# A change to a kernel

A Trainium2 kernel in raw Bass. Each change is traced through the code before it is run; then its result is given, and at the end why.

## The inputs

From the reference program:

~~~python
kernel_name = 'mk_vit_tower_d1_tok_img768_r4_ff21cc'
~~~

The reference program's inputs, by name, type and shape:

~~~text
x: float32 [32, 3, 96, 96]
L0_tok_ln_weight: float32 [3840]
L0_tok_ln_bias: float32 [3840]
L0_tok_proj_weight: float32 [192, 3840]
L0_tok_proj_bias: float32 [192]
L0_attn_time_decay: float32 [192]
L0_attn_time_first: float32 [192]
L0_attn_mix_k: float32 [192]
L0_attn_mix_v: float32 [192]
L0_attn_mix_r: float32 [192]
L0_attn_Wk: float32 [192, 192]
L0_attn_Wv: float32 [192, 192]
L0_attn_Wr: float32 [192, 192]
L0_attn_Wo: float32 [192, 192]
L0_ffn_gate_weight: float32 [16, 192]
L0_ffn_Wg: float32 [16, 768, 192]
L0_ffn_Wu: float32 [16, 768, 192]
L0_ffn_Wd: float32 [16, 192, 768]
L0_ffn_Ws_g: float32 [384, 192]
L0_ffn_Ws_u: float32 [384, 192]
L0_ffn_Ws_d: float32 [192, 384]
~~~

## The kernel

This version passes the check below. Parts that the changes do not touch are left out, as marked.

~~~python
import concourse.bass as bass
from concourse import mybir
from contextlib import ExitStack
B, CH, HW, PATCH = 32, 3, 96, 16
SEG = (HW // PATCH) ** 2
T = B * SEG
C = 192
CB = C - 128
PD = PATCH * PATCH * 5 * CH
WIN = CH * ((PATCH + 2) ** 2 - 4)
KC = 120
NJ = WIN // KC
NT = T // 128
NS = T // SEG + T // SEG // 2
SA = B
HT = T // 2
E, TOPK = 16, 2
CAP = -(-T // E * TOPK)
HC = CAP // 2
F = 4 * C
# ... lines 21 to 23 left out
XSC = 256.0
WSC = 2048.0
XH = 4 * 128 + 2 * E
FD = FM * C
WE = 2 * F + F + FD
WX = 2 * (2 * F + FD) + 2 * F
RING = 4
ROUNDS = 15
LN_EPS = 1e-5
NEG = -1e38
def vit_tower_kernel(nc, xwin, wshift, kconst, proj_b, chan, wattn, gate_t, wshared, wexp_gu, wexp_d, wexp_last, out):
    fp32 = mybir.dt.float32
    f16 = mybir.dt.float16
# ... lines 37 to 41 left out
    AX = mybir.AxisListType
    ds = bass.ds
    ctx = ExitStack()
    with ctx:
        def sb(name, shape, dt=fp32):
            return ctx.enter_context(nc.sbuf_tensor(name, shape, dt))
        def sem(name):
            return ctx.enter_context(nc.semaphore(name))
# ... lines 50 to 55 left out
        Xq = R2[0:KC, 0:2 * T].rearrange("p (b t) -> p b t", b=2)
        sqs = R2[0:KC, 2 * T:3 * T]
        o_lb = 3 * T
        lbp = R2[0:KC, o_lb:o_lb + 10 * C].rearrange("p (b s c) -> p b s c", b=2, s=5)
        lbs = R2[0:KC, o_lb + 10 * C:o_lb + 15 * C].rearrange("p (s c) -> p s c", s=5)
        KCN = sb("KCN", [KC, NJ, 11])
        ones = sb("ones", [128, 128])
        pbr = sb("pbr", [1, C])
        csum = sb("csum", [128, 2, C])
        st = sb("st", [128, 8, NT])
        nmu, ex2, musq, rstd0, rstd1, rstd2, half = (st[:, k, :] for k in range(7))
        bst = sb("bst", [128, NT, 6])
        bag = sb("bag", [128, NT, 2])
        h = sb("h", [128, NT, C])
        xn = sb("xn", [128, NT, C])
        XW = sb("XW", [128, NT * XH // 2], i32)
        Wc = XW[0:KC, 0:NJ * (C + 1)].bitcast(fp32).rearrange("p (j c) -> p j c", j=NJ)
        xr = XW[:].bitcast(f16).rearrange("p (i c) -> p i c", i=NT)
        ident = sb("ident", [128, 128])
        ident16 = sb("ident16", [128, 128], f16)
# ... lines 76 to 81 stand in the diff
        WGs = sb("WGs", [128, 2, E])
        WGh = sb("WGh", [128, 3, E], f16)
        WS = sb("WS", [128, 2 * (2 * FS + FSM * C) + 2 * FS], f16)
        ring = sb("ring", [128, RING, WX], f16)
        def slot(R, k):
            return R[:, k * SL:(k + 1) * SL].rearrange("p (s t) -> p s t", s=NS)
        def flat(R, k, n=NS * SEG):
            return R[:, k * SL:k * SL + n]
        xt, dx = flat(R2, 0), flat(R2, 1)
        xm = [flat(R2, 2 + m) for m in range(3)]
        kp, mm, cc, aa, bb, vv, bv, er = (slot(R1, k) for k in range(8))
        rf = ring[:].rearrange("p r w -> p (r w)").bitcast(fp32)
        num, den, e1, e2, nn, wp = (slot(rf, k) for k in range(6))
        tt = cc
        yy = flat(R1, 0)
        yA, yB = yy[:, 0:T], yy[:, T:T + HT]
        yv = yy.rearrange("p (s t) -> p s t", s=NS)
        xt2 = R2[:, 0:2 * T].bitcast(f16).rearrange("p (k t) -> p k t", k=4)
        o_fs = 2 * T
# ... lines 101 to 118 left out
        abT = R1[0:HC, o[0]:o[0] + 256].bitcast(f16).rearrange("p (d h q) -> p d h q", d=2, h=2)
# ... lines 120 to 122 left out
        A0 = R1[0:HC, o[0]:o[0] + 1024].bitcast(f16).rearrange("p (g q) -> p g q", g=16)
        o[0] += 1024
        B1 = R1[0:HC, o[0]:o[0] + 2304].bitcast(f16).rearrange("p (g q) -> p g q", g=16)
        o[0] += 2304
        Ld = carve(E * 18)
        L1 = carve(18)
        Lr = carve(HC)
        o_ex = o[0]
        yo = R1[0:HC, o[0]:o[0] + 4 * C].rearrange("p (b h c) -> p b h c", b=2, h=2)
        o[0] += 4 * C
        xg = R1[0:HC, o[0]:o[0] + 4 * XH].bitcast(f16).rearrange("p (b h c) -> p b h c", b=4, h=2)
        o[0] += 4 * XH
        xgi = xg.bitcast(i32)
        xgT = R1[:, o[0]:o[0] + 4 * CAP].bitcast(f16).rearrange("p (b k t) -> p b k t", b=2, k=4)
# ... lines 137 to 139 left out
        assert o[0] <= NJ * T + NJ * 5 * C
        o_hot = 2 * T + 3 * FSM * 384
        sg = R2[:, o_hot:o_hot + FM * CAP].rearrange("p (m t) -> p m t", m=FM)
        hf = R2[:, o_hot + FM * CAP:o_hot + 2 * FM * CAP].rearrange("p (m t) -> p m t", m=FM)
        hT = R2[:, 0:2 * FM * CAP].bitcast(f16).rearrange("p (b x m t) -> p b x m t", b=2, x=2, m=FM)
        assert o_hot + 2 * FM * CAP <= 5 * SL
        small = sb("small", [128, 40])
        cands = sb("cands", [128, 2, 4], i32)
        flip = sb("flip", [128, 1], i32)
        trial = sb("trial", [128, ROUNDS + 1, 4], i32)
        cnt = sb("cnt", [128, 3], bf16)
# ... lines 151 to 158 stand in the diff
        rmask = sb("rmask", [128, E, 2])
        idx = sb("idx", [HC, 2 * E], u32)
        ps = ctx.enter_context(nc.psum_tensor("ps", [128, 8, 512], fp32))
# ... lines 162 to 171 left out
        s_lo = {x: sem(f"s_lo{x}") for x in "GDR"}
        s_shi = sem("s_shi")
        s_slo = sem("s_slo")
        s_xhi = sem("s_xhi")
        s_xlo2 = sem("s_xlo2")
        s_scl = sem("s_scl")
        s_tt = sem("s_tt")
        s_num = sem("s_num")
        s_nn = sem("s_nn")
# ... lines 181 to 187 stand in the diff
        s_xlo = sem("s_xlo")
        s_gwh = sem("s_gwh")
        s_hs = sem("s_hs")
# ... lines 191 to 193 left out
        s_const = sem("s_const")
# ... lines 195 to 204 left out
        s_b = sem("s_b")
        s_var = [sem(f"s_var{k}") for k in range(3)]
        s_rs = [sem(f"s_rs{k}") for k in range(3)]
        s_pl = sem("s_pl")
        s_xn = [sem(f"s_xn{k}") for k in range(2)]
        s_tp = [sem(f"s_tp{k}") for k in range(2)]
        s_xt = [sem(f"s_xt{k}") for k in range(2)]
        s_mix = sem("s_mix")
        s_w = sem("s_w")
        s_pad = sem("s_pad")
        s_proj = sem("s_proj")
        s_ev = sem("s_ev")
# ... lines 217 to 219 left out
        s_y = sem("s_y")
        s_at = sem("s_at")
# ... lines 222 to 251 left out
        def split_hi(a, w, to, f, d, c0=0, c1=None):
            c1 = 2 * f + d if c1 is None else c1
            return a.activation(to[:, c0:c1], w[:, c0:c1], ACT.Copy, scale=WSC)
        def split_hi_last(a, w, to, f, d, u):
            n, p = 2 * f + d, 64 * u
            return a.activation(to[p:p + 64, 2 * n + f * u:2 * n + f * u + f], w[p:p + 64, n:n + f], ACT.Copy, scale=WSC)
        def split_lo(v, w, to, f, d, c0=0, c1=None):
            n = 2 * f + d
            c1 = n if c1 is None else c1
            return v.scalar_tensor_tensor(to[:, n + c0:n + c1], w[:, c0:c1], WSC, to[:, c0:c1], ALU.mult, ALU.subtract)
        def split_lo_last(v, w, to, f, d, u):
            n, p, q = 2 * f + d, 64 * u, 64 - 64 * u
            c = 2 * n + f * u
            return v.scalar_tensor_tensor(to[q:q + 64, c:c + f], w[p:p + 64, n:n + f], WSC, to[p:p + 64, c:c + f],
                                          ALU.mult, ALU.subtract)
        shared_work = [("hidden", c) for c in range(3)]
        for n in range(1, 4):
            shared_work += [("hidden", 3 * n)] * (n < 3) + [("out", 3 * n - 3 + k) for k in range(3)]
            shared_work += [("hidden", 3 * n + k) for k in (1, 2)] * (n < 3)
        parts = {"R": (2 * F + FD, WE), "G": (0, 2 * F), "D": (2 * F, 2 * F + FD)}
# ... lines 272 to 284 stand in the diff
                              ALU.mult).then_inc(s_a1[k], 1)
        @block.sync
        def _(sp):
            sp.dma_start(KCN[:], kconst).then_inc(s_kc, 16)
            sp.dma_start(chn[:], chan).then_inc(s_ch, 16)
# ... lines 290 to 295 left out
            sp.wait_ge(s_y, 3)
# ... lines 297 to 303 left out
            sp.dma_start(xrows.rearrange("(i p) c -> p i c", p=128), XW[:].rearrange("p (i c) -> p i c", i=NT)).then_inc(s_rowd, 16)
# ... lines 305 to 309 left out
            with sp.Fori(1, E // 2) as pair:
                for b in range(2):
                    for x, (c0, c1) in parts.items():
                        sp.wait_ge(s_lo[x], pair * 2 + (b - 1))
                        sp.dma_start(raw[:, b, c0:c1], wpair[x][ds(pair, 1), b].rearrange("a p w -> p (a w)")).then_inc(s_raw[x][b], 16)
        @block.gpsimd
        def _(pool):
            g = nc.gpsimd
            g.memset(half, -0.5)
# ... lines 319 to 362 stand in the diff
            last.then_inc(s_const, 1)
            for j in range(NJ):
                pool.wait_ge(s_lbp, j + 1)
                if j == 0:
                    g.tensor_copy(lbs, lbp[:, 0]).then_inc(s_lb, 1)
                else:
                    pool.wait_ge(s_lb, j)
# ... lines 370 to 379 stand in the diff
                    for w in range(3):
                        for s in range(8):
                            last = g.tensor_copy(GZ[:, w, s, :].rearrange("p (e q) -> p e q", e=E)[:, :, s], WGh[:, w, :])
                    last.then_inc(s_gz, 1)
                    for n, k_ in enumerate(second):
                        q, s0, s1 = groups[k_]
                        fl, cur, prev = views(s0, s1)
                        pool.wait_ge(s_ev, 8 + 2 * k_)
                        pool.wait_ge(s_exp, 4 * n + 4)
# ... lines 389 to 407 stand in the diff
                        g.tensor_tensor(xm[2][:, c0:c1], xm[2][:, c0:c1], xt[:, c0:c1], ALU.add).then_inc(s_mixr, 1)
            for i in range(NT):
                pool.wait_ge(s_xhi, i + 1)
                pool.wait_ge(s_xn[1], i + 1)
                g.tensor_tensor(xr[:, i, 256 + C:512], xn[:, i, 128:C], xr[:, i, C:256], ALU.subtract).then_inc(s_xlo2, 1)
            def first_lo(x):
                pool.wait_ge(s_hi[x], 1)
                w, to, n = raw[:, 0, :], ring[:, 0, :], 2 * F + FD
                if x == "R":
                    for u in range(2):
                        p, q, c = 64 * u, 64 - 64 * u, 2 * n + F * u
                        if u:
                            pool.wait_ge(s_cross, 1)
                        last = g.tensor_tensor(to[q:q + 64, c:c + F], w[p:p + 64, n:n + F], to[p:p + 64, c:c + F],
                                               ALU.subtract)
                        if u == 0:
                            last.then_inc(s_cross, 1)
                else:
                    c0, c1 = parts[x]
                    last = g.tensor_tensor(to[:, n + c0:n + c1], w[:, c0:c1], to[:, c0:c1], ALU.subtract)
# ... lines 428 to 444 stand in the diff
                if e >= 4:
                    pool.wait_ge(s_yo, e - 3)
                for hh in range(2):
                    g.indirect_dma_start(xgi[:, e % 4, hh, :], None, xrows,
                                         bass.IndirectOffsetOnAxis(idx[:, 2 * e + hh:2 * e + hh + 1], 0)).then_inc(s_xg[e % 4], 16)
            def scatter(e):
# ... lines 451 to 454 left out
                for hh in range(2):
                    g.indirect_dma_start(out, bass.IndirectOffsetOnAxis(idx[:, 2 * e + hh:2 * e + hh + 1], 0),
                                         yo[:, e % 2, hh, :], None, compute_op=ALU.add).then_inc(s_add[hh], 16)
# ... lines 458 to 460 left out
            for e in range(E):
                for q in range(2):
                    pool.wait_ge(s_hhi, 2 * e + q + 1)
                    g.tensor_tensor(hT[:, e % 2, 1, 3 * q:3 * q + 3, :], hf[:, 3 * q:3 * q + 3, :],
                                    hT[:, e % 2, 0, 3 * q:3 * q + 3, :], ALU.subtract).then_inc(s_h, 1)
# ... lines 466 to 473 left out
        def _(act):
# ... lines 475 to 489 left out
            a.activation(wdec[:], chn[:, :, 3], ACT.Exp).then_inc(s_w, 1)
            act.wait_ge(s_tp[0], 4)
            a.copy(xt[:, 0:512], ps[:, 0, :])
            a.copy(xt[0:64, T:T + 512], ps[0:64, 3, :])
            act.wait_ge(s_tp[0], 8)
# ... lines 495 to 497 left out
            act.wait_ge(s_tp[0], 9)
            a.copy(xt[:, 1024:T], ps[:, 2, 0:128]).then_inc(s_xt[0], 1)
            a.copy(xt[64:128, T + 448:T + HT], ps[0:64, 5, 0:128]).then_inc(s_xt[0], 1)
            act.wait_ge(s_mix, 5)
            for q, (c0, c1) in enumerate(((0, T), (T, T + HT))):
                a.activation(xm[2][:, c0:c1], dx[:, c0:c1], ACT.Copy, scale=mix1[:, q, 2:3]).then_inc(s_mixp, 1)
            act.wait_ge(s_pad, 4)
            def region(n):
                return ps[:, n % 8, 0:288].rearrange("p (s t) -> p s t", t=SEG)
            def keys_or_values(x, n0):
                for n in range(n0, n0 + 6):
                    q = n % 6
                    act.wait_ge(s_proj, n + 1)
                    a.copy(x[:, 8 * q:8 * q + 8, 1:SEG + 1], region(n)).then_inc(s_ev, 1)
            def exponentials(k_):
                q, s0, s1 = groups[k_]
                for k, x in enumerate((aa, bb, e1, e2)):
                    act.wait_ge(s_arg, 4 * k_ + k + 1)
                    a.activation(x[:, s0:s1, 1:], x[:, s0:s1, 1:], ACT.Exp).then_inc(s_exp, 1)
            keys_or_values(kp, 0)
# ... lines 518 to 539 stand in the diff
                last = split_hi_last(a, raw[:, 1, :], WS, FS, FSM * C, u)
            last.then_inc(s_shi, 1)
            def first_hi(x):
# ... lines 543 to 549 stand in the diff
                        last = a.copy(ring[p:p + 64, 0, 2 * n + F * u:2 * n + F * u + F], raw[p:p + 64, 0, n:n + F])
# ... lines 551 to 557 stand in the diff
            a.activation(scores, ps[:, 7, 0:NT * E].rearrange("p (i e) -> p i e", i=NT), ACT.Exp,
                         scale=-1.0 / (XSC * WSC)).then_inc(s_est, 1)
            for c in range(3 * FSM):
# ... lines 561 to 564 left out
                a.activation(sgs[:, m, :], ps[:, 2 * (c % 2), 0:384], ACT.Silu, scale=1.0 / (XSC * WSC)).then_inc(s_ssg, 1)
                act.wait_ge(s_hs, c + 1)
                if n and m == 0:
                    act.wait_ge(s_dn, 3 * n)
# ... lines 569 to 576 stand in the diff
                split_hi(a, raw[:, 1, :], ring[:, 1, :], F, FD, *parts[x]).then_inc(s_hi[x], 1)
            split_hi_last(a, raw[:, 1, :], ring[:, 1, :], F, FD, 0)
            split_hi_last(a, raw[:, 1, :], ring[:, 1, :], F, FD, 1).then_inc(s_hi["R"], 1)
            act.wait_ge(s_xgt, 1)
            xg_out(0)
            def gates(g4, k):
                e = g4 * 4 + k
                b = k % 2
                static = isinstance(g4, int)
                ahead = not (static and e + 2 >= E)
                landed = 8 * (e - k) + 16 * (k // 2) + 32
                to = ring[:, (k + 2) % RING, :]
                for q in range(2):
                    act.wait_ge(s_eg, 2 * e + q + 1)
                    a.activation(sg[:, 3 * q:3 * q + 3, :], ps[:, q, 0:3 * CAP].rearrange("p (m t) -> p m t", m=3),
                                 ACT.Silu, scale=1.0 / (XSC * WSC)).then_inc(s_sg, 1)
                    if q == 0:
                        if ahead:
                            act.wait_ge(s_raw["R"][b], landed)
                            split_hi_last(a, raw[:, b, :], to, F, FD, 0)
# ... lines 597 to 599 left out
                    a.copy(hT[:, b, 0, 3 * q:3 * q + 3, :], hf[:, 3 * q:3 * q + 3, :]).then_inc(s_hhi, 1)
                    if q == 0 and ahead:
                        split_hi_last(a, raw[:, b, :], to, F, FD, 1).then_inc(s_hi["R"], 1)
# ... lines 603 to 605 left out
                if ahead:
                    for x in "GD":
                        act.wait_ge(s_raw[x][b], landed)
                        split_hi(a, raw[:, b, :], to, F, FD, *parts[x]).then_inc(s_hi[x], 1)
# ... lines 610 to 617 left out
        def _(dve):
# ... lines 619 to 621 left out
            for j in range(NJ):
                dve.wait_ge(s_ws[j], 16)
                v.tensor_scalar(Wc[:, j, 0:C], Ws[:, j, 0, :], KCN[:, j, 0:1], None, ALU.mult).then_inc(s_acc, 1)
                for s in range(1, 5):
                    dve.wait_ge(s_acc, 4 * j + s)
                    v.scalar_tensor_tensor(Wc[:, j, 0:C], Ws[:, j, s, :], KCN[:, j, s:s + 1], Wc[:, j, 0:C],
                                           ALU.mult, ALU.add).then_inc(s_acc if s < 4 else s_wc, 1)
# ... lines 629 to 631 left out
                else:
                    dve.wait_ge(s_sq, j)
                    v.scalar_tensor_tensor(sqs, Xq[:, j % 2, :], KCN[:, j, 10:11], sqs, ALU.mult,
# ... lines 635 to 641 stand in the diff
            v.tensor_scalar(nmu[:, 8:9], ps[:, 4, C:C + 1], -1.0 / PD, None, ALU.mult).then_inc(s_b, 1)
            v.tensor_copy(csum[:, 0, :], ps[:, 5, 0:C]).then_inc(s_b, 1)
            dve.wait_ge(s_b, 2)
            v.tensor_tensor(musq, nmu, nmu, ALU.mult).then_inc(s_b, 1)
            for i in range(NT):
                b, c = tokcol(i)
                if i == 5:
                    dve.wait_ge(s_tok, 2)
                    dve.wait_ge(s_b, 3)
                    v.scalar_tensor_tensor(ex2, ps[:, 6, 0:NT], 1.0 / PD, musq, ALU.mult, ALU.subtract).then_inc(s_var[0], 1)
                v.scalar_tensor_tensor(h[:, i, :], csum[:, 0, :], nmu[:, i:i + 1], ps[:, b, c:c + C],
                                       ALU.mult, ALU.add).then_inc(s_b, 1)
# ... lines 654 to 682 stand in the diff
            v.tensor_copy(WGh[:, 0, :], WGs[:, 0, :])
            v.tensor_copy(WGh[0:64, 2, :], WGs[0:64, 1, :]).then_inc(s_mix, 1)
            dve.wait_ge(s_mix, 1)
# ... lines 686 to 691 stand in the diff
            v.tensor_tensor(dx[:, T + 1:], xt[:, T + 1:], xt[:, T:NS * SEG - 1], ALU.subtract).then_inc(s_mix, 1)
            dve.wait_ge(s_mix, 4)
            v.tensor_copy(dx.rearrange("p (s t) -> p s t", t=SEG)[:, :, 0],
                          xt.rearrange("p (s t) -> p s t", t=SEG)[:, :, 0]).then_inc(s_mix, 1)
            dve.wait_ge(s_mix, 5)
            for m in range(2):
                for q, (c0, c1) in enumerate(((0, T), (T, T + HT))):
                    v.scalar_tensor_tensor(xm[m][:, c0:c1], dx[:, c0:c1], mix1[:, q, m:m + 1], xt[:, c0:c1],
                                           ALU.mult, ALU.add).then_inc(s_mix, 1)
            u = [0]
            def step(ins):
                u[0] += 1
                ins.then_inc(s_v, 1)
                dve.wait_ge(s_v, u[0])
            dve.wait_ge(s_pad, 4)
            for n, (q, s0, s1) in enumerate(groups):
                fl, cur, prev = views(s0, s1)
                dve.wait_ge(s_ev, 2 * n + 2)
                step(v.tensor_tensor_scan(fl(mm), fl(wp), fl(kp), NEG, ALU.add, ALU.max))
                v.scalar_tensor_tensor(cur(cc), prev(mm), wp[:, s0, 1:2], cur(kp), ALU.add, ALU.subtract)
                step(v.scalar_tensor_tensor(cur(nn), cur(kp), chn[:, q, 4:5], prev(mm), ALU.add, ALU.subtract))
                v.tensor_scalar(cur(aa), cur(cc), 0.0, None, ALU.min).then_inc(s_arg, 1)
                v.tensor_scalar(cur(bb), cur(cc), -1.0, 0.0, ALU.mult, ALU.min).then_inc(s_arg, 1)
                v.tensor_scalar(cur(e1), cur(nn), -1.0, 0.0, ALU.mult, ALU.min).then_inc(s_arg, 1)
                v.tensor_scalar(cur(e2), cur(nn), 0.0, None, ALU.min).then_inc(s_arg, 1)
            for n, k_ in enumerate(second):
                q, s0, s1 = groups[k_]
                fl, cur, prev = views(s0, s1)
                dve.wait_ge(s_ev, 8 + 2 * k_)
                dve.wait_ge(s_exp, 4 * n + 2)
                v.tensor_tensor(cur(bv), cur(bb), cur(vv), ALU.mult).then_inc(s_v, 1)
                step(v.tensor_tensor_scan(fl(den), fl(aa), fl(bb), 0.0, ALU.mult, ALU.add))
                u[0] += 1
                dve.wait_ge(s_v, u[0])
                v.tensor_tensor_scan(fl(num), fl(aa), fl(bv), 0.0, ALU.mult, ALU.add).then_inc(s_num, 1)
# ... lines 727 to 754 stand in the diff
                last = split_lo_last(v, raw[:, 1, :], WS, FS, FSM * C, u)
            last.then_inc(s_slo, 1)
            def expert_lo(x, e, slot_, b):
                dve.wait_ge(s_hi[x], e + 1)
                if x == "R":
                    split_lo_last(v, raw[:, b, :], ring[:, slot_, :], F, FD, 0)
                    last = split_lo_last(v, raw[:, b, :], ring[:, slot_, :], F, FD, 1)
                else:
                    last = split_lo(v, raw[:, b, :], ring[:, slot_, :], F, FD, *parts[x])
                last.then_inc(s_lo[x], 1)
            r = [0]
            def rs(ins):
                r[0] += 1
                ins.then_inc(s_r, 1)
                dve.wait_ge(s_r, r[0])
# ... lines 770 to 776 stand in the diff
                for c, to in enumerate((scr, gt, eq)):
                    last = v.tensor_scalar(to, sc, cands[:, b % 2, c + 1:c + 2].bitcast(fp32), None, ALU.is_ge, ALU.add,
                                           accum_out=cnt[:, c:c + 1])
                last.then_inc(s_cnt, 1)
            def decide(b):
                dve.wait_ge(s_tot, b + 1)
                rs(v.tensor_scalar(small[:, 4:7], ps[:, 7, 256:259], CAP - 0.5, None, ALU.is_ge, ALU.add,
                                   accum_out=small[:, 7:8]))
                rs(v.tensor_scalar(flip[:], small[:, 7:8], float(1 << (2 * (ROUNDS - 1 - b))), None, ALU.mult))
                rs(v.scalar_tensor_tensor(cands[:, (b + 1) % 2, :], trial[:, b + 1, :], flip[:, 0:1],
                                          cands[:, b % 2, 0:1].to_broadcast([128, 4]), ALU.bitwise_xor, ALU.bitwise_xor))
# ... lines 788 to 794 left out
            def shared_out(i):
                dve.wait_ge(s_dn, i + 1)
                v.scalar_tensor_tensor(h[:, i, :], ps[:, 4 + i % 2, 0:C], 1.0 / (XSC * WSC), h[:, i, :],
                                       ALU.mult, ALU.add).then_inc(s_ysh, 1)
            def rank_above():
                thr = cands[:, ROUNDS % 2, 0:1].bitcast(fp32)
                v.tensor_scalar(gt, sc, thr, None, ALU.is_gt, ALU.add, accum_out=cnt[:, 0:1])
                v.tensor_scalar(eq, sc, thr, None, ALU.is_equal, ALU.add, accum_out=cnt[:, 1:2]).then_inc(s_cnt, 1)
# ... lines 803 to 813 left out
            def place():
# ... lines 815 to 817 left out
                rs(v.tensor_scalar(ai, slt, 1.0 / 18, -9.5 / 18, ALU.mult, ALU.add))
                rs(v.tensor_copy(af, ai))
                v.scalar_tensor_tensor(bf, af, -18.0, slt, ALU.mult, ALU.add).then_inc(s_cnt, 1)
            count(0)
            for b, (kind, i) in enumerate(shared_work):
# ... lines 823 to 834 left out
                    shared_out(i)
                if b == 2:
                    dve.wait_ge(s_est, 1)
# ... lines 838 to 861 stand in the diff
            v.tensor_copy(idx[:], ps[0:HC, 7, 320:320 + 2 * E]).then_inc(s_idx, 1)
            def outputs(g4, k):
                e = g4 * 4 + k
                dve.wait_ge(s_ed, e + 1)
                if not (isinstance(g4, int) and e < 2):
                    dve.wait_ge(s_add[0], (e - 1) * 16)
                    dve.wait_ge(s_add[1], (e - 1) * 16)
                for hh in range(2):
                    last = v.tensor_scalar(yo[:, k % 2, hh, :], ps[0:HC, 5 + k % 2, 256 * hh:256 * hh + C],
                                           xg[:, k, hh, 512:XH].bitcast(fp32)[:, ds(e, 1)], 1.0 / (XSC * WSC),
                                           ALU.mult, ALU.mult)
                last.then_inc(s_yo, 1)
            def hidden(g4, k):
                e = g4 * 4 + k
                ahead = not (isinstance(g4, int) and e + 1 >= E)
                nxt = (e + 1, (k + 1) % RING, (k + 1) % 2)
                if ahead:
                    expert_lo("R", *nxt)
# ... lines 880 to 899 left out
        def _(pe):
# ... lines 901 to 924 left out
            for i in range(NT):
                if i == 0:
                    pe.wait_ge(s_const, 1)
                pe.wait_ge(s_xn[0], i + 1)
                t.transpose(ps[:, i // 4, 128 * (i % 4):128 * (i % 4) + 128], xn[:, i, 0:128], ident[:])
                last = t.transpose(ps[0:64, 3 + i // 4, 128 * (i % 4):128 * (i % 4) + 128], xn[:, i, 128:C], ident[:])
                last.then_inc(s_tp[0], 1)
            pe.wait_ge(s_wa, 16)
            pe.wait_ge(s_xt[0], 2)
            for n in range(18):
                m, q = n // 6, n % 6
                if n >= 8:
                    pe.wait_ge(s_ev, n - 7)
# ... lines 938 to 957 left out
            pe.wait_ge(s_ev, 18)
# ... lines 959 to 963 left out
            pe.wait_ge(s_y, 1)
            for i in range(whole):
                main_channels(i, True)
            pe.wait_ge(s_y, 2)
            for i in range(NT):
# ... lines 969 to 974 left out
                if i < whole:
                    last.then_inc(s_at, 1)
            pe.wait_ge(s_y, 3)
# ... lines 978 to 989 stand in the diff
            pe.wait_ge(s_xt2, 2)
            pe.wait_ge(s_gz, 1)
            terms = ((0, 0), (1, 0), (0, 2), (2, 1), (2, 3))
            for s in range(8):
                for x, (w, k) in enumerate(terms):
                    last = t.matmul(ps[:, 6, 0:CAP], GZ[:, w, s, :], xt2[:, k, CAP * s:CAP * s + CAP],
                                    start=(s == 0 and x == 0), stop=(s == 7 and x == 4))
            last.then_inc(s_sl, 1)
            for i in range(NT):
                for x, (w, k) in enumerate(terms):
                    last = t.matmul(ps[:, 7, E * i:E * i + E], xt2[:, k, 128 * i:128 * i + 128], WGh[:, w, :],
# ... lines 1001 to 1018 left out
            for b, (kind, i) in enumerate(shared_work):
# ... lines 1020 to 1029 left out
                else:
# ... lines 1031 to 1034 left out
                    for m in range(FSM):
                        for y, (x, w) in enumerate(((0, 0), (0, 1), (1, 0))):
# ... lines 1037 to 1045 left out
            pe.wait_ge(s_cnt, ROUNDS + 3)
            for d, x in enumerate((af, bf)):
                for hh in range(2):
# ... lines 1049 to 1062 stand in the diff
                for hh in range(2):
                    for x in range(4):
                        o_ = ps[:, 4, HC * x + HC // 2 * hh:HC * x + HC // 2 * hh + HC // 2]
                        last = t.transpose(o_.bitcast(f16), xg[:, k, hh, 128 * x:128 * x + 128], ident16[0:HC, 0:HC])
                last.then_inc(s_xgt, 1)
            def up(g4, k):
                e = g4 * 4 + k
                b = k % 2
                pe.wait_ge(s_lo["G"], e + 1)
                pe.wait_ge(s_lo["R"], e + 1)
                pe.wait_ge(s_xgs, e + 1)
                for q in range(2):
                    if not (isinstance(g4, int) and e == 0):
# ... lines 1076 to 1084 left out
            def down(g4, k):
                e = g4 * 4 + k
                pe.wait_ge(s_h, 2 * e + 2)
                pe.wait_ge(s_lo["D"], e + 1)
# ... lines 1089 to 1168 left out
~~~

## The check

Each version is built for the chip and then run in the instruction-level simulator with its race detector on. The run must end, and the outputs must be finite and agree with the reference within bounds. A version can fail by a data race, a semaphore race, a deadlock, NaN or inf, wrong values, a read of memory that it has not written, or a refusal by the build. The simulator fills memory that was never written with NaN and refuses most reads of bytes that still belong to an earlier tile.

## Change 1, to the kernel above

~~~diff
--- before.py
+++ after.py
@@ -76,6 +76,7 @@
         chn = sb("chn", [128, 2, 5])
         mix1 = sb("mix1", [128, 2, 3])
         wdec = sb("wdec", [128, 2])
+        early = sb("early", [128, 1])
         WA = sb("WA", [128, 8, C])
         WG = sb("WG", [128, 2, E])
         GZ = sb("GZ", [128, 3, 8, 128], f16)
@@ -151,8 +152,6 @@
         same = sb("same", [128, 128], bf16)
         before = sb("before", [128, 128], bf16)
         samef = sb("samef", [128, 2, 128])
-        iota8 = sb("iota8", [HC, 8], f16)
-        iota18 = sb("iota18", [HC, 18], f16)
         ids = sb("ids", [HC, 16], f16)
         emask = sb("emask", [128, E])
         amask = sb("amask", [128, 4])
@@ -181,7 +180,9 @@
         s_res = sem("s_res")
         s_bn = sem("s_bn")
         s_cross = sem("s_cross")
+        s_mask = sem("s_mask")
         s_ab = sem("s_ab")
+        s_a0 = sem("s_a0")
         s_a1 = [sem(f"s_a1{k}") for k in range(4)]
         s_b1 = sem("s_b1")
         s_xt2 = sem("s_xt2")
@@ -272,13 +273,15 @@
         def tokcol(i):
             return i // 2, 256 * (i % 2)
         wexp = {"G": wexp_gu, "D": wexp_d, "R": wexp_last}
+        ln_parts = ((0, 4), (4, NT))
         groups = ((0, 0, SA // 2), (0, SA // 2, SA), (1, SA, NS))
         second = (0, 2, 1)
+        def transposed_out(copy, j):
+            return copy(xt2[:, 2 * (j % 2):2 * (j % 2) + 2, 512 * (j // 2):512 * (j // 2) + 512],
+                        ps[:, j, :].bitcast(f16).rearrange("p (k t) -> p k t", k=2))
         def views(s0, s1):
             return (lambda x: x[:, s0:s1, :].rearrange("p s t -> p (s t)"), lambda x: x[:, s0:s1, 1:],
                     lambda x: x[:, s0:s1, 0:SEG])
-        def digits(d, k):
-            return abT[:, d, k // 2, :].rearrange("p (e s) -> p s e", e=E)[:, 4 * (k % 2):4 * (k % 2) + 4, :]
         def times_ids(eng, k):
             g4 = slice(4 * k, 4 * k + 4)
             eng.tensor_tensor(A1[:, g4, :], A0[:, g4, :], ids[:, g4].unsqueeze(2).to_broadcast([HC, 4, 128]),
@@ -319,44 +322,28 @@
             g.memset(ones[:], 1.0).then_inc(s_ones, 1)
             g.memset(ident[:], 1.0).then_inc(s_pl, 1)
             g.memset(samef[:], 1.0).then_inc(s_pl, 1)
-            g.memset(emask[:], 1.0).then_inc(s_pl, 1)
-            g.memset(rmask[:], 1.0).then_inc(s_pl, 1)
             g.memset(GZ[:], 0.0).then_inc(s_pl, 1)
-            pool.wait_ge(s_pl, 5)
+            pool.wait_ge(s_pl, 3)
             g.affine_select(out=ident[:], in_=ident[:], compare_op=ALU.is_equal, fill=0.0, base=0,
                             pattern=[[-1, 128]], channel_multiplier=1).then_inc(s_const, 1)
             sv = samef[:, 0, :].rearrange("p (e s) -> p e s", e=E)
             g.affine_select(out=sv, in_=sv, compare_op=ALU.is_ge, fill=0.0, base=0,
                             pattern=[[-8, E], [0, 8]], channel_multiplier=1).then_inc(s_pl, 1)
-            pool.wait_ge(s_pl, 6)
+            pool.wait_ge(s_pl, 4)
             g.affine_select(out=sv, in_=sv, compare_op=ALU.is_ge, fill=0.0, base=7,
                             pattern=[[8, E], [0, 8]], channel_multiplier=-1).then_inc(s_pl, 1)
-            pool.wait_ge(s_pl, 7)
+            pool.wait_ge(s_pl, 5)
             g.affine_select(out=samef[:, 1, :], in_=samef[:, 0, :], compare_op=ALU.is_gt, fill=0.0, base=0,
                             pattern=[[1, 128]], channel_multiplier=-1).then_inc(s_pl, 1)
-            pool.wait_ge(s_pl, 8)
+            pool.wait_ge(s_pl, 6)
             g.tensor_copy(same[:], samef[:, 0, :])
             pool.wait_ge(s_const, 1)
             g.tensor_copy(ident16[:], ident[:])
             g.tensor_copy(before[:], samef[:, 1, :]).then_inc(s_const, 1)
-            g.affine_select(out=emask[:], in_=emask[:], compare_op=ALU.is_ge, fill=0.0, base=0,
-                            pattern=[[-8, E]], channel_multiplier=1).then_inc(s_pl, 1)
-            pool.wait_ge(s_pl, 9)
-            g.affine_select(out=emask[:], in_=emask[:], compare_op=ALU.is_ge, fill=0.0, base=7,
-                            pattern=[[8, E]], channel_multiplier=-1).then_inc(s_const, 1)
-            g.affine_select(out=rmask[:], in_=rmask[:], compare_op=ALU.is_ge, fill=0.0, base=0,
-                            pattern=[[-8, E], [-4, 2]], channel_multiplier=1).then_inc(s_pl, 1)
-            pool.wait_ge(s_pl, 10)
-            g.affine_select(out=rmask[:], in_=rmask[:], compare_op=ALU.is_ge, fill=0.0, base=3,
-                            pattern=[[8, E], [4, 2]], channel_multiplier=-1).then_inc(s_const, 1)
-            g.iota(iota8[:], pattern=[[1, 8]], base=0, channel_multiplier=0,
-                   allow_small_or_imprecise_dtypes=True)
-            g.iota(iota18[:], pattern=[[1, 18]], base=1, channel_multiplier=0,
-                   allow_small_or_imprecise_dtypes=True)
             g.iota(ids[:].rearrange("p (h s) -> p h s", h=2), pattern=[[HC, 2], [CAP, 8]], base=0,
                    channel_multiplier=1, allow_small_or_imprecise_dtypes=True).then_inc(s_const, 1)
             g.memset(trial[:], 0).then_inc(s_const, 1)
-            pool.wait_ge(s_const, 6)
+            pool.wait_ge(s_const, 4)
             for b in range(ROUNDS):
                 for c in range(1, 4):
                     last = g.memset(trial[:, b, c:c + 1], c << (2 * (ROUNDS - 1 - b)))
@@ -370,10 +357,6 @@
                     g.tensor_tensor(lbs, lbs, lbp[:, j % 2], ALU.add).then_inc(s_lb, 1)
             g.memset(wp[:, :, 1:], 0.0)
             g.memset(wp[:, :, 0], NEG).then_inc(s_pad, 1)
-            pool.wait_ge(s_pad, 1)
-            pool.wait_ge(s_w, 1)
-            for q, (s0, s1) in enumerate(((0, SA), (SA, NS))):
-                g.tensor_scalar(wp[:, s0:s1, 1:], wp[:, s0:s1, 1:], wdec[:, q:q + 1], None, ALU.subtract).then_inc(s_pad, 1)
             for k, (v, r) in enumerate(((ex2, rstd0), (bag[:, :, 1], rstd1), (bag[:, :, 1], rstd2))):
                 if k == 2:
                     pool.wait_ge(s_gwh, 2)
@@ -389,19 +372,29 @@
                         g.tensor_tensor(cur(tt), cur(e2), cur(vv), ALU.mult).then_inc(s_tt, 1)
                         pool.wait_ge(s_num, n + 1)
                         g.tensor_tensor(cur(nn), cur(e1), prev(num), ALU.mult).then_inc(s_nn, 1)
-                        pool.wait_ge(s_nn, 2 * n + 1)
+                        pool.wait_ge(s_nn, 3 * n + 1)
                         pool.wait_ge(s_tt, n + 1)
                         g.tensor_tensor(cur(nn), cur(nn), cur(tt), ALU.add).then_inc(s_nn, 1)
-                pool.wait_ge(s_var[k], 1)
-                g.tensor_scalar(r, v, LN_EPS, 1.0 if k < 2 else XSC ** -2, ALU.add, ALU.mult).then_inc(s_pl, 1)
-                pool.wait_ge(s_pl, 11 + k)
-                g.tensor_tensor(r, r, half, ALU.pow).then_inc(s_rs[k], 1)
+                        pool.wait_ge(s_nn, 3 * n + 2)
+                        pool.wait_ge(s_ev, 14 + 2 * k_)
+                        g.tensor_tensor(cur(nn), cur(nn), cur(er), ALU.mult).then_inc(s_nn, 1)
+                for j, (i0, i1) in enumerate(ln_parts):
+                    pool.wait_ge(s_var[k], j + 1 if k else 1)
+                    g.tensor_scalar(r[:, i0:i1], v[:, i0:i1], LN_EPS, 1.0 if k < 2 else XSC ** -2, ALU.add,
+                                    ALU.mult).then_inc(s_pl, 1)
+                    pool.wait_ge(s_pl, 7 + 2 * k + j)
+                    g.tensor_tensor(r[:, i0:i1], r[:, i0:i1], half[:, i0:i1], ALU.pow).then_inc(s_rs[k], 1)
                 if k == 0:
                     g.memset(kp[:, :, 0], NEG)
                     g.memset(mm[:, :, 0], NEG)
                     for x in (vv, aa, bv, bb):
                         last = g.memset(x[:, :, 0], 0.0)
                     last.then_inc(s_pad, 1)
+                    pool.wait_ge(s_pad, 1)
+                    pool.wait_ge(s_w, 1)
+                    for q, (s0, s1) in enumerate(((0, SA), (SA, NS))):
+                        g.tensor_scalar(wp[:, s0:s1, 1:], wp[:, s0:s1, 1:], wdec[:, q:q + 1], None,
+                                        ALU.subtract).then_inc(s_pad, 1)
                 if k == 1:
                     for q, (c0, c1) in enumerate(((0, T), (T, T + HT))):
                         pool.wait_ge(s_mixp, q + 1)
@@ -428,17 +421,17 @@
                 last.then_inc(s_lo[x], 1)
                 if x == "R":
                     pool.wait_ge(s_lo[x], 1)
-            first_lo("G")
             for c in range(3 * FSM):
                 pool.wait_ge(s_hhi_s, c + 1)
                 m = c % FSM
                 g.tensor_tensor(hsT[:, 1, m, :], hsf[:, m, :], hsT[:, 0, m, :], ALU.subtract).then_inc(s_sh, 1)
             pool.wait_ge(s_sh, 3 * FSM)
             first_lo("R")
+            first_lo("G")
+            pool.wait_ge(s_a0, 1)
+            for k in range(1, 4):
+                times_ids(g, k)
             first_lo("D")
-            for k in range(1, 4):
-                pool.wait_ge(s_a1[k], 1)
-                times_ids(g, k)
             pool.wait_ge(s_idx, 1)
             pool.wait_ge(s_rowd, 16)
             def gather(e):
@@ -518,22 +511,21 @@
             exponentials(second[0])
             keys_or_values(vv, 6)
             exponentials(second[1])
+            exponentials(second[2])
             for n in range(12, 18):
                 q = n % 6
                 act.wait_ge(s_proj, n + 1)
-                a.activation(er[:, 8 * q:8 * q + 8, 1:SEG + 1], region(n), ACT.Exp, scale=-1.0).then_inc(s_ev, 1)
-            exponentials(second[2])
+                a.activation(er[:, 8 * q:8 * q + 8, 1:SEG + 1], region(n), ACT.Sigmoid).then_inc(s_ev, 1)
+            a.activation(early[:], chn[:, 0, 3:4], ACT.Exp)
             for i in range(NT):
                 act.wait_ge(s_xn[1], i + 1)
                 a.copy(xr[:, i, 0:C], xn[:, i, :])
                 a.copy(xr[:, i, C:256], xn[:, i, 128:C]).then_inc(s_xhi, 1)
-            for k in range(2):
-                act.wait_ge(s_tp[1], k + 1)
-                last = a.copy(xt2[:, k, 0:1024], ps[:, k, :].bitcast(f16))
-            act.wait_ge(s_tp[1], 4)
-            for k in range(4):
-                last = a.copy(xt2[:, k, 1024:T], ps[:, 4, 64 * k:64 * k + 64].bitcast(f16))
-            last.then_inc(s_xt[1], 1)
+            for j in (0, 2):
+                act.wait_ge(s_tp[1], 4 * (j // 2 + 1))
+                transposed_out(a.copy, j)
+            act.wait_ge(s_tp[1], NT)
+            a.copy(xt2[:, :, 1024:T], ps[:, 4, 0:256].bitcast(f16).rearrange("p (k t) -> p k t", k=4)).then_inc(s_xt[1], 1)
             act.wait_ge(s_rawS, 16)
             split_hi(a, raw[:, 1, :], WS, FS, FSM * C)
             for u in range(2):
@@ -543,7 +535,7 @@
                 c0, c1 = parts[x]
                 act.wait_ge(s_raw[x][0], 16)
                 a.activation(raw[:, 0, c0:c1], raw[:, 0, c0:c1], ACT.Copy, scale=WSC).then_inc(s_scl, 1)
-                act.wait_ge(s_scl, 1 + "GRD".index(x))
+                act.wait_ge(s_scl, 1 + "RGD".index(x))
                 if x == "R":
                     for u in range(2):
                         p, n = 64 * u, 2 * F + FD
@@ -551,7 +543,6 @@
                 else:
                     last = a.copy(ring[:, 0, c0:c1], raw[:, 0, c0:c1])
                 last.then_inc(s_hi[x], 1)
-            first_hi("G")
             act.wait_ge(s_sl, 1)
             a.activation(sc, ps[:, 6, 0:CAP], ACT.Exp, scale=-1.0 / (XSC * WSC)).then_inc(s_es, 1)
             act.wait_ge(s_st, 1)
@@ -569,8 +560,8 @@
                 a.copy(hsT[:, 0, m, :], hsf[:, m, :]).then_inc(s_hhi_s, 1)
             def xg_out(b):
                 a.copy(xgT[:, b, :, :], ps[:, 4, 0:2 * CAP].bitcast(f16).rearrange("p (k t) -> p k t", k=4)).then_inc(s_xgs, 1)
-            first_hi("R")
-            first_hi("D")
+            for x in "RGD":
+                first_hi(x)
             for x in "GDR":
                 act.wait_ge(s_raw[x][1], 16)
             for x in "GD":
@@ -635,7 +626,9 @@
                                            ALU.add).then_inc(s_sq, 1)
             v.memset(small[:], 0.0)
             dve.wait_ge(s_const, 1)
-            v.tensor_reduce(amask[:], ident[:].rearrange("p (q a) -> p a q", a=4), AX.X, ALU.add)
+            v.tensor_reduce(emask[:], ident[:].rearrange("p (a e) -> p e a", e=E), AX.X, ALU.add)
+            v.tensor_reduce(rmask[:], ident[:].rearrange("p (h a e) -> p e h a", h=2, a=4), AX.X, ALU.add)
+            v.tensor_reduce(amask[:], ident[:].rearrange("p (h a e) -> p a h e", h=2, a=4), AX.XY, ALU.add).then_inc(s_mask, 1)
             dve.wait_ge(s_tok, 1)
             v.tensor_scalar(nmu[:, 0:8].rearrange("p (a b) -> p a b", b=2),
                             ps[:, 0:4, :].rearrange("p a (b c) -> p a b c", b=2)[:, :, :, C], -1.0 / PD, None, ALU.mult)
@@ -654,29 +647,28 @@
             dve.wait_ge(s_tok, 3)
             v.tensor_copy(csum[:, 1, :], ps[:, 7, 0:C]).then_inc(s_b, 1)
             dve.wait_ge(s_b, 4 + NT)
-            dve.wait_ge(s_rs[0], 1)
-            for i in range(NT):
-                v.scalar_tensor_tensor(h[:, i, :], h[:, i, :], rstd0[:, i:i + 1], csum[:, 1, :],
-                                       ALU.mult, ALU.add).then_inc(s_b, 1)
             def tile_stats(k, i):
                 v.bn_stats(bst[:, i, :], h[:, i, :]).then_inc(s_bn, 1)
-            def aggregate(k):
-                for i in range(NT):
+            def aggregate(k, i0, i1):
+                for i in range(i0, i1):
                     dve.wait_ge(s_bn, NT * (k - 1) + i + 1)
                     last = v.bn_aggr(bag[:, i, :], bst[:, i, :])
                 last.then_inc(s_var[k], 1)
-            def normalise(k, r):
-                dve.wait_ge(s_rs[k], 1)
-                dve.wait_ge(s_var[k], 1)
-                for i in range(NT):
-                    last = v.tensor_scalar(xn[:, i, 0:C], h[:, i, :], bag[:, i, 0:1], r[:, i:i + 1],
-                                           ALU.subtract, ALU.mult)
-                    last.then_inc(s_xn[k - 1], 1)
-            for i in range(NT):
-                dve.wait_ge(s_b, 5 + NT + i)
-                tile_stats(1, i)
-            aggregate(1)
-            normalise(1, rstd1)
+            def normalise(k, r, j):
+                dve.wait_ge(s_rs[k], j + 1)
+                dve.wait_ge(s_var[k], j + 1)
+                for i in range(*ln_parts[j]):
+                    v.tensor_scalar(xn[:, i, 0:C], h[:, i, :], bag[:, i, 0:1], r[:, i:i + 1],
+                                    ALU.subtract, ALU.mult).then_inc(s_xn[k - 1], 1)
+            for j, (i0, i1) in enumerate(ln_parts):
+                dve.wait_ge(s_rs[0], j + 1)
+                for i in range(i0, i1):
+                    v.scalar_tensor_tensor(h[:, i, :], h[:, i, :], rstd0[:, i:i + 1], csum[:, 1, :],
+                                           ALU.mult, ALU.add).then_inc(s_b, 1)
+                for i in range(i0, i1):
+                    dve.wait_ge(s_b, 5 + NT + i)
+                    tile_stats(1, i)
+                aggregate(1, i0, i1)
             dve.wait_ge(s_wg, 16)
             v.tensor_scalar(WGs[:], WG[:], WSC, None, ALU.mult).then_inc(s_gwh, 1)
             dve.wait_ge(s_gwh, 1)
@@ -686,6 +678,8 @@
             v.tensor_tensor(WGh[:, 1, :], WGs[:, 0, :], WGh[:, 0, :], ALU.subtract)
             v.tensor_tensor(WGh[64:128, 2, :], WGs[0:64, 1, :], WGh[0:64, 2, :], ALU.subtract).then_inc(s_gwh, 1)
             v.tensor_scalar(mix1[:], chn[:, :, 0:3], -1.0, None, ALU.add).then_inc(s_mix, 1)
+            for j in range(2):
+                normalise(1, rstd1, j)
             dve.wait_ge(s_xt[0], 1)
             v.tensor_tensor(dx[:, 1:T], xt[:, 1:T], xt[:, 0:T - 1], ALU.subtract).then_inc(s_mix, 1)
             dve.wait_ge(s_xt[0], 2)
@@ -727,28 +721,33 @@
                 dve.wait_ge(s_exp, 4 * n + 4)
                 step(v.tensor_tensor(cur(bb), cur(e1), prev(den), ALU.mult))
                 step(v.tensor_tensor(cur(bb), cur(bb), cur(e2), ALU.add))
-                dve.wait_ge(s_ev, 14 + 2 * k_)
-                step(v.scalar_tensor_tensor(cur(bb), cur(er), 1.0, cur(bb), ALU.add, ALU.mult))
-                step(v.reciprocal(cur(bb), cur(bb)))
-                dve.wait_ge(s_nn, 2 * n + 2)
-                v.tensor_tensor(yv[:, s0:s1, :], cur(nn), cur(bb), ALU.mult).then_inc(s_y, 1)
-            for i in range(NT):
-                dve.wait_ge(s_at, min(NT, i // 2 * 2 + 2))
-                v.tensor_tensor(h[:, i, :], h[:, i, :], ps[:, i // 2, 256 * (i % 2):256 * (i % 2) + C],
-                                ALU.add).then_inc(s_res, 1)
-                if i:
-                    dve.wait_ge(s_res, i)
-                    tile_stats(2, i - 1)
-            dve.wait_ge(s_res, NT)
-            tile_stats(2, NT - 1)
-            aggregate(2)
-            normalise(2, rstd2)
-            for i in range(NT):
-                dve.wait_ge(s_xhi, i + 1)
-                v.tensor_tensor(xr[:, i, 256:256 + C], xn[:, i, :], xr[:, i, 0:C], ALU.subtract).then_inc(s_xlo, 1)
-            for k in range(2, 4):
-                dve.wait_ge(s_tp[1], k + 1)
-                v.tensor_copy(xt2[:, k, 0:1024], ps[:, k, :].bitcast(f16)).then_inc(s_xt2, 1)
+                sm = (s0 + s1) // 2
+                x, y, xy = bb[:, s0:sm, 1:], bb[:, sm:s1, 1:], mm[:, s0:sm, 1:]
+                step(v.tensor_tensor(xy, x, y, ALU.mult))
+                step(v.reciprocal(xy, xy))
+                v.tensor_tensor(aa[:, s0:sm, 1:], xy, y, ALU.mult)
+                step(v.tensor_tensor(aa[:, sm:s1, 1:], xy, x, ALU.mult))
+                dve.wait_ge(s_nn, 3 * n + 3)
+                v.tensor_tensor(yv[:, s0:s1, :], cur(nn), cur(aa), ALU.mult).then_inc(s_y, 1)
+            for i0, i1 in ln_parts:
+                for i in range(i0, i1):
+                    dve.wait_ge(s_at, min(NT, i // 2 * 2 + 2))
+                    v.tensor_tensor(h[:, i, :], h[:, i, :], ps[:, i // 2, 256 * (i % 2):256 * (i % 2) + C],
+                                    ALU.add).then_inc(s_res, 1)
+                    if i > i0:
+                        dve.wait_ge(s_res, i)
+                        tile_stats(2, i - 1)
+                dve.wait_ge(s_res, i1)
+                tile_stats(2, i1 - 1)
+                aggregate(2, i0, i1)
+            for j, (i0, i1) in enumerate(ln_parts):
+                normalise(2, rstd2, j)
+                for i in range(i0, i1):
+                    dve.wait_ge(s_xhi, i + 1)
+                    v.tensor_tensor(xr[:, i, 256:256 + C], xn[:, i, :], xr[:, i, 0:C], ALU.subtract).then_inc(s_xlo, 1)
+            for j in (1, 3):
+                dve.wait_ge(s_tp[1], 4 * (j // 2 + 1))
+                transposed_out(v.tensor_copy, j).then_inc(s_xt2, 1)
             dve.wait_ge(s_shi, 1)
             split_lo(v, raw[:, 1, :], WS, FS, FSM * C)
             for u in range(2):
@@ -770,7 +769,7 @@
             dve.wait_ge(s_es, 1)
             rs(v.tensor_scalar(sc, sc, 1.0, None, ALU.add))
             rs(v.reciprocal(sc, sc))
-            dve.wait_ge(s_const, 7)
+            dve.wait_ge(s_const, 5)
             v.memset(zc, 1.0)
             rs(v.tensor_copy(cands[:, 0, :], trial[:, 0, :]))
             def count(b):
@@ -838,24 +837,25 @@
                     rs(v.tensor_scalar(scores, scores, 1.0, None, ALU.add))
                     v.reciprocal(scores, scores).then_inc(s_row, 1)
             dve.wait_ge(s_rp, 3)
-            v.tensor_copy(abT, ps[0:HC, 6, :].rearrange("p (d h q) -> p d h q", d=2, h=2)).then_inc(s_ab, 1)
+            v.tensor_copy(abT.rearrange("p d h (s e) -> p (d h) s e", s=8),
+                          ps[0:HC, 6, :].rearrange("p (x e s) -> p x s e", x=4, e=E)).then_inc(s_ab, 1)
             dve.wait_ge(s_ab, 1)
-            for k in range(4):
-                v.tensor_tensor(A0[:, 4 * k:4 * k + 4, :].rearrange("p g (e a) -> p g e a", e=E),
-                                digits(0, k).unsqueeze(3).to_broadcast([HC, 4, E, 8]),
-                                iota8[:].unsqueeze(1).unsqueeze(1).to_broadcast([HC, 4, E, 8]),
-                                ALU.is_equal).then_inc(s_a1[k], 1)
-            dve.wait_ge(s_a1[0], 1)
+            digit = abT.rearrange("p d h (s e) -> p d (h s) e", s=8)
+            for a_ in range(8):
+                last = v.tensor_scalar(A0[:, :, E * a_:E * a_ + E], digit[:, 0], float(a_), None, ALU.is_equal)
+            last.then_inc(s_a0, 1)
+            dve.wait_ge(s_a0, 1)
             times_ids(v, 0)
-            for k in range(4):
-                v.tensor_tensor(B1[:, 4 * k:4 * k + 4, :].rearrange("p g (e b) -> p g e b", e=E),
-                                digits(1, k).unsqueeze(3).to_broadcast([HC, 4, E, 18]),
-                                iota18[:].unsqueeze(1).unsqueeze(1).to_broadcast([HC, 4, E, 18]),
-                                ALU.is_equal).then_inc(s_b1, 1)
+            for hh in range(2):
+                for b_ in range(18):
+                    last = v.tensor_scalar(B1[:, 8 * hh:8 * hh + 8, E * b_:E * b_ + E], digit[:, 1, 8 * hh:8 * hh + 8],
+                                           float(b_ + 1), None, ALU.is_equal)
+                last.then_inc(s_b1, 1)
             dve.wait_ge(s_rp, 4)
-            rs(v.tensor_tensor(Ld.rearrange("p (e b) -> p e b", e=E), ps[:, 6, 0:E * 18].rearrange("p (e b) -> p e b", e=E),
-                               emask[:].unsqueeze(2).to_broadcast([128, E, 18]), ALU.mult))
-            rs(v.tensor_reduce(L1, Ld.rearrange("p (e b) -> p b e", e=E), AX.X, ALU.add))
+            dve.wait_ge(s_mask, 1)
+            rs(v.tensor_tensor(Ld.rearrange("p (b e) -> p b e", e=E), ps[:, 6, 0:E * 18].rearrange("p (b e) -> p b e", e=E),
+                               emask[:].unsqueeze(1).to_broadcast([128, 18, E]), ALU.mult))
+            rs(v.tensor_reduce(L1, Ld.rearrange("p (b e) -> p b e", e=E), AX.X, ALU.add))
             v.tensor_tensor(Lr.rearrange("p (a b) -> p a b", a=4), L1.unsqueeze(1).to_broadcast([128, 4, 18]),
                             amask[:].unsqueeze(2).to_broadcast([128, 4, 18]), ALU.mult).then_inc(s_cnt, 1)
             dve.wait_ge(s_rp, 5)
@@ -978,12 +978,13 @@
             for i in range(whole, NT):
                 main_channels(i, False).then_inc(s_at, 1)
             pe.wait_ge(s_const, 2)
-            for k in range(4):
-                for i in range(NT):
-                    pe.wait_ge(s_xhi if k < 2 else s_xlo, i + 1)
-                    if k == 3:
-                        pe.wait_ge(s_xlo2, i + 1)
-                    to = ps[:, k, 64 * i:64 * i + 64] if i < 8 else ps[:, 4, 64 * k:64 * k + 64]
+            for i in range(NT):
+                pe.wait_ge(s_xhi, i + 1)
+                pe.wait_ge(s_xlo, i + 1)
+                pe.wait_ge(s_xlo2, i + 1)
+                for k in range(4):
+                    c = 256 * (k % 2) + 64 * (i % 4)
+                    to = ps[:, 2 * (i // 4) + k // 2, c:c + 64] if i < 8 else ps[:, 4, 64 * k:64 * k + 64]
                     last = t.transpose(to.bitcast(f16), xr[:, i, 128 * k:128 * k + 128], ident16[:])
                 last.then_inc(s_tp[1], 1)
             pe.wait_ge(s_xt[1], 1)
@@ -1049,14 +1050,14 @@
                     last = t.transpose(ps[0:HC, 6, 256 * d + 128 * hh:256 * d + 128 * hh + 128],
                                        x[:, HC * hh:HC * hh + HC], ident[:])
             last.then_inc(s_rp, 1)
-            pe.wait_ge(s_const, 5)
+            pe.wait_ge(s_const, 3)
             for g_ in range(16):
-                pe.wait_ge(s_a1[g_ // 4], 2)
-                pe.wait_ge(s_b1, g_ // 4 + 1)
+                pe.wait_ge(s_a1[g_ // 4], 1)
+                pe.wait_ge(s_b1, g_ // 8 + 1)
                 last = t.matmul(ps[:, 6, 0:E * 18], A1[:, g_, :], B1[:, g_, :], start=(g_ == 0), stop=(g_ == 15))
             last.then_inc(s_rp, 1)
             pe.wait_ge(s_cnt, ROUNDS + 4)
-            pe.wait_ge(s_const, 4)
+            pe.wait_ge(s_mask, 1)
             t.matmul(ps[0:HC, 7, 320:320 + 2 * E], Lr, rmask[:].rearrange("p e h -> p (e h)"), start=True,
                      stop=True).then_inc(s_rp, 1)
             def xg_in(k):
~~~

### Trace

1. The diff, in order.
- Names: adds `early`, `s_mask`, `s_a0`; removes `iota8`, `iota18`. Adds `ln_parts` = (0,4),(4,9) and `transposed_out`; drops `digits`.
- Pool setup: masks leave Pool; `s_pl` and `s_const` are renumbered; the `wp` subtraction moves after the k=0 root.
- Pool loop: `nn` gains a product with `er`; roots split in two. `first_lo` order becomes R, G, times_ids, D.
- ACT: third exponentials before `er`; `er` by Sigmoid; `early` Exp; new `xt2` copies; `first_hi` order R, G, D.
- DVE: masks reduced from `ident`; split layer norms; WGh and `mix1` before `normalise(1)`; paired reciprocal; routing digits in (s e) order.
- PE: transposes into banks 2*(i//4)+k//2; new waits on `s_const`, `s_a1`, `s_b1`, `s_mask`.

2. Do Pool counts hold? Three memsets give `s_pl` 3; the `sv` selects give 4 and 5, `samef` 6. The roots then give 7+2k+j: 7 and 8 for k=0, 11 and 12 for k=2. `s_const`: ident 1, `before` 2, ids 3, trial 4, last trial memset 5. DVE waits 5, PE waits 3 for routing and 2 for `ident16`. The counts agree.

3. `s_pad`: `wp` memset 1, column memsets 2, two subtractions 3 and 4. DVE and ACT wait for 4, so all five writers are covered. `wdec` is ordered by `s_w`; ACT raises it before waiting on `s_tp[0]`, so no cycle arises.

4. Split norms. `s_rs[0]` goes 1, 2 and DVE waits j+1. `s_b` is 13 before the h loop; i=0 waits 14, i=4 waits 18, i=8 waits 22, each the count just made. `s_bn` for k=2 goes 10..18 in tile order, because i=4 skips `tile_stats` and tile 3 was done at the end of part 0. `aggregate(2,4,9)` waits 14..18. `bag` halves are disjoint while Pool reads part 0. This closes.

5. Does `mix1` still follow the load of `chn`? It now stands before `normalise(1)`, behind `s_rs[0]` 2 and `s_wg` 16, and Pool no longer waits `s_w` before that root. Formerly `s_rs[0]` implied `s_w`, hence ACT's read of `chn`. No printed DVE line waits `s_ch`. DVE's opening lines 619 to 621 are left out and could hold such a wait, as they could for `KCN`, which is also read with no printed wait. This remains open, not proved.

6. WKV tail, n=1, k_=2. Pool: product gives `s_nn` 4, sum 5 after wait 4, `er` product 6 after wait 5 and `s_ev` 18. Sequences 32..47 are q=4,5, whose `er` increments are 17 and 18. DVE waits 3n+3=6. For k_=0 the wait is 14 and for k_=1 it is 16. The third exponentials need `s_arg` 8, from a DVE loop needing only `s_ev` 6; PE's n=12 needs `s_ev` 5. No cycle.

7. Reciprocal pair. For s0=0, s1=16, sm=8: mm = x*y, inverted; aa first half = inverse*y = 1/x, second half = 1/y. `mm` was last read in the first DVE loop and `aa` by the two earlier DVE scans. `step` waits its own count on each dependent result, and the unsignalled first `aa` write is ahead of the signalled second on a strict FIFO. The denominators lie between about 1 and 37, since one of e1, e2 is 1; at t=0 e2 is 1 and e1 is 0. Sigmoid equals the former 1/(1+exp(-r)). The values close.

8. Transposes. i=5, k=3: bank 2*1+1=3, column 256+64=320, that is f16 640. `transposed_out(j=3)` reads k=2..3, t=512..1023; f16 640 is second k, t=128, matching token 640. i=8 goes to bank 4, 64k, copied as (k t). ACT and DVE read banks 0, 1 after `s_tp[1]` 4, while PE writes banks 2, 3; then 8 for those; then 9 for bank 4. The Trainium skill's PSUM page counts collisions per bank and quadrant, and no bank is shared at one time. DVE's residual reads of banks 0..4 all precede `normalise(2)`, on which `s_xhi` depends. PE waits `s_xt[1]` and two `s_xt2`.

9. Masks. `ident` viewed (a e) sums to 1 where p%16=e. `rmask` is (e,h) for p=64h+16a+e, `amask` selects a. A0 column 16a+e with a in 0..7 is 64h+16a'+e, agreeing. B1 column is 16b+e; Ld keeps equal e and sums to 18 values. The `abT` copy turns (e s) into (s e), with d,h strides 256,128 and h,s strides 128,16 mergeable. g=(h s) agrees with `ids`. Outputs are fp32 reductions; the last bumps `s_mask`, waited by DVE and PE.

10. Routing semaphores. Only `times_ids` raises `s_a1[k]`, once each; PE waits 1. `s_b1` rises twice and g//8+1 is at most 2. A0 is complete before `s_a0`. Bank 6 is rewritten only after `s_a1[0]`, behind `s_ab`. This closes.

11. `first_lo("D")` now follows `times_ids`. Could DVE's D increment for expert 1 precede Pool's first? `"RGD".index` matches the `s_scl` order. R and G stand ahead of `times_ids`, and `s_a1` leads through PE to DVE. For D, expert 0 needs `s_xgs`, from gather 0, which Pool issues after D on one queue. The skill's overview of SWDGE places its descriptor generation on the Q7 cores, and its PSUM page calls the GpSimd queue strict FIFO. That supports the order, although the sites of DVE's D calls (880 to 899) are left out. Pool's first D depends on ACT's D copy and that on a DMA, not on the gather, so no cycle appears.

12. `early` reads a `chn` already used by ACT for `wdec` and is read by nobody. Space: 52 bytes of iota tiles go and 4 bytes come.

13. Weighing. No certain fault appears in the printed lines. The riskiest access is `mix1` reading `chn`, with no printed DVE wait on `s_ch`. Second is the `s_lo["D"]` order, supported by `gather` standing after `first_lo("D")` on Pool. Everything else closes on counted semaphores, notably the `wait_ge(s_nn, 3 * n + 3)` behind the new `er` product. The forecast is a pass with those reservations.

Verdict before the run: it passes the check (chance of passing: 62 in 100).

### Result

The version failed with a semaphore race.

~~~text
SemaphoreRace: DVE (I-1918) increments semaphore 132:s_loD from 1 to 2 and is not ordered after SP (I-4377)'s wait for it >= 1, which can be met by Pool (I-383) (incremented it to 1) and also by this update: on hardware the wait may pass after either.
~~~

## Trying a fix

The message says that SP's wait for `s_loD` >= 1 can be met by Pool's I-383, and that DVE's I-1918 raises 1 to 2 unordered. Pool's increment is `first_lo("D")`; DVE's is `expert_lo` for expert 1. Formerly D stood before `times_ids`, whose `s_a1` led through PE to DVE. Change 1 moved `first_lo("D")` after `times_ids`, leaving only `gather` behind it. Step 11 took that for an order, but issuing a DMA later on Pool's queue does not wait for an earlier subtraction to complete. A repair can order expert 1's increment after Pool's. A DVE wait in `expert_lo` supplies this directly, keeps Pool's new order, covers G and R too, and needs no guess about the left-out call sites.

~~~diff
--- before.py
+++ after.py
@@ -756,4 +756,6 @@
             def expert_lo(x, e, slot_, b):
                 dve.wait_ge(s_hi[x], e + 1)
+                if isinstance(e, int) and e == 1:
+                    dve.wait_ge(s_lo[x], 1)
                 if x == "R":
                     split_lo_last(v, raw[:, b, :], ring[:, slot_, :], F, FD, 0)
~~~

With the new wait, DVE can raise `s_lo[x]` to 2 only after Pool's increment, which is the one SP's wait counts. The risk is a cycle: Pool's D needs `s_a0` from DVE, so the expert 1 call must stand after the routing digits, which is likely, since the earlier order reached DVE through `s_a1`. Only a static expert 1 gets the wait, and the peeled first group makes it static. A second, hidden fault remains possible. Chance of passing: 85 in 100.

The patched version passed the check.

The run confirms that the added wait closes the reported race, and the check found no second fault behind it; the patched version was not run on a chip. The patch cures the fault and keeps Pool's new order, with DVE's expert 1 now held to Pool's first update. In the first try, "leaving only `gather` behind it" is false: the `hT` subtractions also follow. That expert 1 is static rests on left-out call sites, so "needs no guess about the left-out call sites" is false too.

## Why change 1 failed

A wait for at least a count is sound when an increment that it did not count is ordered after the wait, or after the increments that it counted. The message applies this rule to SP's wait. Before the change the update passed through `s_a1`, PE and `s_rp` to DVE, likely the order that the checker accepted. `dve.wait_ge(s_hi[x], e + 1)` reaches back only to ACT.

On a chip, if DVE counts first, SP's DMA could overwrite `raw[:, 0, c0:c1]` while Pool reads it.

The trace in hindsight. Step 11 asked the right question and closed it wrongly: "from gather 0, which Pool issues after D on one queue". It took issue order for completion order, citing strict FIFO and core placement. The Trainium skill's GPSIMD page says that a core may start the next instruction while others still work. `first_lo` waits for its own update only under `if x == "R":`, so D has no such wait before the gather. The printed diff shows the D call crossing `times_ids`, the link that step 11 itself relied on for R and G.

Step 13 then ranked `mix1` reading `chn` as riskiest. The patched version keeps that placement and passed the check, so the checker found no race there. Its second-placed suspicion, `s_lo["D"]`, was the actual fault and was ranked lower on the same gather argument. Step 3's "all five writers" is a miscount: the printed lines show ten writes and four increments of `s_pad`. Its conclusion is not affected.

To carry over. When an instruction that raises a semaphore shared with another engine is moved past the work that carried its order, look for what still puts the other engine's increment after the wait, or after the completion of the increment that the wait counts. A gather issued later on Pool gives neither by itself.
